# A change to a kernel

A Trainium2 kernel in Tile for eight cores. Each change is traced through the code before it is run; then its result is given, and at the end why.

## The inputs

From the reference program:

~~~python
kernel_name = 'mk_conv_preact_d1_conv_nchw128_9bf02f'
def setup_float32(seed: int = 0):
    np.random.seed(seed)
    _w = jnp.asarray
    def _rec_inputs():
        import jax
        import jax.numpy as jnp
        _gk = jax.random.key(0)
        x = -0.000296 + 1 * jax.random.normal(jax.random.fold_in(_gk, 1), (160, 128, 32, 32), jnp.float32)
        return x
    x = _rec_inputs()
    def _L0_conv_setup():
        import jax, jax.numpy as jnp
        import numpy as np
        N = 5
        IN_CH = 128
        OUT_CH = 128
        K = 3
        STRIDE = 1
        PAD = 1
        RES_DENOS = (3.0, 5.0)
        def _ste_floor(v):
            return v + jax.lax.stop_gradient(jnp.floor(v) - v)
        key = jax.random.key(0)
        kx, ku = jax.random.split(key)
        D = IN_CH * OUT_CH * K * K
        x = jax.random.normal(kx, (160, IN_CH, 32, 32), dtype=jnp.float32)
        U = jax.random.normal(ku, (N, D), dtype=jnp.float32) * jnp.sqrt(2.0 / D).astype(jnp.float32)
        return {'x': x, 'U': U}
    _L0_conv_all = _L0_conv_setup()
    _L0_conv_in = {k: v for k, v in _L0_conv_all.items() if k in ('U', )}
    del _L0_conv_all
    return {
        "x": x,
        "L0_conv_U": _L0_conv_in["U"],
    }
def setup_inputs():
    return {k: jnp.asarray(v).astype(jnp.bfloat16) for k, v in setup_float32(0).items()}
~~~

## The kernel

This version passes the check below.

~~~python
import concourse.bass as bass
import concourse.tile as tile
from concourse import mybir
from concourse.libnrt import get_dma_mask_from_physical, logical_to_physical_core_id, PhysicalAddress
from concourse.masks import make_identity
BF = mybir.dt.bfloat16
F32 = mybir.dt.float32
ET = mybir.EngineType
ALU = mybir.AluOpType
ACTF = mybir.ActivationFunctionType
AX = mybir.AxisListType
N_ARMS = 256
COUNTS = (4, 4, 5, 5, 5)
SLOTS = 3
MAGIC = 1.5 * 2.0**23
AHEAD = 6
def input_shard_spec():
    return {}
POS = [(s, p) for s in range(5) for p in range(COUNTS[s])]
FIRST = [sum(COUNTS[:s]) for s in range(5)]
N_POS = len(POS)
def image_of(rank, j):
    s, p = POS[j]
    shared = 7 * COUNTS[s]
    q = shared + p if rank == 0 else 7 * p + rank - 1
    if q >= 32:
        return None
    return 5 * q + s
OWN = sum(image_of(0, j) is not None for j in range(N_POS))
MSGS = [(j, h, 2 * j + h) for j in range(4) for h in range(2)]
MSGS += [(j, None, (1, 2, 4, 6, 8, 9)[j % 6]) for j in range(4, N_POS)]
N_SEM = 10
GROUPS = (((1,), (2,), (4,), (5, 6), (3,), (7,)), ((1, 2), (4, 5, 6), (3, 7)))
N_ARRIVED = len(GROUPS[0]) + len(GROUPS[1]) * (N_SEM - 1)
def groups_of(m):
    return GROUPS[min(m, 1)]
def sem_of(r, m):
    (g,) = [i for i, rs in enumerate(groups_of(m)) if r in rs]
    if m == 0:
        return g
    return len(GROUPS[0]) + g * (N_SEM - 1) + MSGS[m][2] - 1
def kernel(tc, ins, outs):
    nc = tc.nc
    x_d = ins["x"].rearrange("b c h w -> c b (h w)")
    u_d = ins["L0_conv_U"].rearrange("n (o k) -> n o k", o=128)
    u_flat = ins["L0_conv_U"].rearrange("n k -> (n k)")
    out_d = outs[0].rearrange("b c h w -> c b (h w)")
    share = 5 * 128 * 1152 // 8
    with (
        tc.sbuf_pool(name="keep", bufs=1) as keep,
        tc.sbuf_pool(name="work", bufs=3) as work,
        tc.psum_pool(name="ps_t", bufs=3) as ps_t,
        tc.psum_pool(name="ps_c", bufs=4) as ps_c,
        tc.psum_pool(name="ps_s", bufs=1) as ps_s,
        tc.manual_schedule(engines={ET.PE, ET.Activation, ET.DVE, ET.SP, ET.Pool}),
    ):
        recv = keep.tile([128, 7, SLOTS * 2048], BF, name="recv")
        every = keep.tile([2, 8, 1], F32, name="every")
        xt = [keep.tile([128, 2048], BF, name=f"x_{i}") for i in range((N_POS + 1) // 2)]
        def part(t, j, h=None):
            at = 1024 * (j % 2)
            return t[:, at : at + 1024] if h is None else t[:, at + 512 * h : at + 512 * h + 512]
        def xs(j, h=None):
            return part(xt[j // 2], j, h)
        ut = [keep.tile([128, 1152], BF, name=f"u_{s}") for s in range(5)]
        wt = [keep.tile([128, 9, 128], BF, name=f"w_{s}") for s in range(5)]
        xp = [keep.tile([128, 34, 34], BF, name=f"xp_{i}") for i in range(4)]
        piece = keep.tile([128, share // 128], BF, name="piece")
        with tc.collective(
            replica_groups=[list(range(8))],
            shared_outs=[recv[:], every[:]],
            sems=N_ARRIVED + SLOTS + 1,
        ) as cc:
            arrived = lambda r, m: cc.sems[sem_of(r, m)]
            ack = cc.sems[N_ARRIVED : N_ARRIVED + SLOTS]
            every_sem = cc.sems[N_ARRIVED + SLOTS]
            def load(items, ranged=False):
                for arm in tc.SwitchCoreId([ET.SP], n=N_ARMS):
                    r = arm.logical % 8
                    if ranged:
                        mine = u_flat[r * share : (r + 1) * share].rearrange("(p f) -> p f", p=128)
                        nc.sync.dma_start(out=piece[:], in_=mine)
                    for it in items:
                        if isinstance(it, tuple):
                            if r:
                                nc.sync.dma_start(out=ut[it[1]][:], in_=u_d[it[1]])
                        elif image_of(r, it) is not None:
                            nc.sync.dma_start(out=xs(it), in_=x_d[:, image_of(r, it), :])
            def target(it):
                return ut[it[1]][:] if isinstance(it, tuple) else xs(it)
            def gate(it):
                if it in scarce:
                    nc.vector.memset(target(it).bitcast(F32), 0.0)
                else:
                    nc.vector.memset(target(it)[:, :2], 0.0)
            load([0], ranged=True)
            nc.sync.dma_start(out=ut[0][:], in_=u_d[0])
            load([1])
            nc.sync.dma_start(out=ut[1][:], in_=u_d[1])
            warm = keep.tile([128, 512], BF, name="warm")
            nc.vector.memset(warm[:], 0.0)
            ones2 = keep.tile([2, 128], BF, name="ones2")
            nc.vector.memset(ones2[:], 1.0)
            half = keep.tile([128, 1], F32, name="half")
            nc.vector.memset(half[:], -0.5 + 2.0**-20)
            eps = keep.tile([128, 1], F32, name="eps")
            nc.vector.memset(eps[:], 1e-5)
            gmask = keep.tile([128, 128], F32, name="gmask")
            nc.vector.memset(gmask[:], 0.25)
            for t in xp:
                nc.vector.memset(t[:, 0:34:33, :], 0.0)
                nc.vector.memset(t[:, :, 0:34:33], 0.0)
            ident = keep.tile([128, 128], BF, name="ident")
            make_identity(nc, ident[:])
            ident15 = keep.tile([128, 128], BF, name="ident15")
            nc.vector.tensor_scalar(out=ident15[:], in0=ident[:], scalar1=15.0, scalar2=None, op0=ALU.mult)
            g3 = gmask[:].rearrange("p (g k) -> p g k", k=4)
            nc.gpsimd.affine_select(
                out=g3, in_=g3, pattern=[[-4, 32], [0, 4]], compare_op=ALU.is_ge,
                fill=0.0, base=0, channel_multiplier=1,
            )
            nc.gpsimd.affine_select(
                out=g3, in_=g3, pattern=[[4, 32], [0, 4]], compare_op=ALU.is_ge,
                fill=0.0, base=3, channel_multiplier=-1,
            )
            folds = [keep.tile([128, 360], BF, name=f"fold_{i}") for i in range(2)]
            part_mask = {}
            for n in (256, 512):
                part_mask[n] = keep.tile([128, 128], F32, name=f"gmask_{n}")
                nc.gpsimd.tensor_scalar(
                    out=part_mask[n][:], in0=gmask[:], scalar1=n / 1024, scalar2=0.0, op0=ALU.mult, op1=ALU.add
                )
            nc.gpsimd.memset(ut[2][:].bitcast(F32), 0.0)
            root = keep.tile([128, 1], F32, name="root")
            nc.scalar.activation(out=root[:], in_=eps[:], func=ACTF.Sqrt)
            def warm_up(n):
                for _ in range(n):
                    pd = ps_c.tile([128, 512], F32, name="ps")
                    nc.tensor.matmul(pd[:], lhsT=warm[:, :128], rhs=warm[:], start=True, stop=True)
            u3 = [u[:].rearrange("p (i t) -> p i t", t=9) for u in ut]
            turned, scaled = {}, {}
            def w_turn(s, c):
                pw = ps_t.tile([128, 3, 128], F32, name="pw")
                for t in range(3):
                    nc.tensor.matmul(pw[:, t, :], lhsT=u3[s][:, :, 3 * c + t], rhs=ident15[:], start=True, stop=True)
                turned[s, c] = pw
            def w_scale(s, a, b, on_dve=False):
                tf = work.tile([128, b - a, 128], F32, name="tf")
                src = turned[s, a // 3][:, a % 3 : a % 3 + b - a, :]
                if on_dve:
                    nc.vector.tensor_scalar(
                        out=tf[:], in0=src, scalar1=inv[:], scalar2=half[:], op0=ALU.mult, op1=ALU.add
                    )
                else:
                    nc.scalar.activation(out=tf[:], in_=src, func=ACTF.Identity, bias=half[:], scale=inv[:])
                scaled[s, a] = tf
            def w_round(s, a, b):
                tf = scaled.pop((s, a))
                nc.vector.tensor_scalar(
                    out=wt[s][:, a:b, :], in0=tf[:], scalar1=MAGIC, scalar2=-MAGIC, op0=ALU.add, op1=ALU.add
                )
            def bn(j, mv, i):
                st = work.tile([128, 2, 6], F32, name="st")
                for h in range(2):
                    nc.vector.bn_stats(out=st[:, h, :], in_=xs(j, h))
                nc.vector.bn_aggr(out=mv[:, i, :], in_=st[:])
                nc.vector.scalar_tensor_tensor(
                    out=mv[:, i, 1:2], in0=mv[:, i, 0:1], scalar=mv[:, i, 0:1], in1=mv[:, i, 1:2],
                    op0=ALU.mult, op1=ALU.add,
                )
            def spread(mv, n):
                pg = ps_s.tile([128, n, 2], F32, name="pt")
                nc.tensor.matmul(pg[:], lhsT=gmask[:], rhs=mv[:], start=True, stop=True)
                return pg
            junk = keep.tile([128, 1024], BF, name="junk")
            def sums(src, mv, i):
                n = src.shape[1]
                for k, func, scale in ((0, ACTF.Identity, 1.0 / 1024), (1, ACTF.Square, 1.0 / 32)):
                    nc.scalar.activation(
                        out=junk[:, :n], in_=src, func=func, scale=scale, accum_out=mv[:, i, k : k + 1]
                    )
            def group_mean(pg, n):
                gm = work.tile([128, n, 2], F32, name="gm")
                nc.vector.tensor_copy(out=gm[:], in_=pg[:])
                return gm
            def deviation(gm, n):
                var = work.tile([128, n], F32, name="var")
                for i in range(n):
                    nc.vector.scalar_tensor_tensor(
                        out=var[:, i : i + 1], in0=gm[:, i, 0:1], scalar=gm[:, i, 0:1], in1=gm[:, i, 1:2],
                        op0=ALU.mult, op1=ALU.subtract,
                    )
                nc.vector.tensor_scalar(
                    out=var[:], in0=var[:], scalar1=0.0, scalar2=-1.0, op0=ALU.min, op1=ALU.mult
                )
                std = work.tile([128, n], F32, name="std")
                nc.scalar.activation(out=std[:], in_=var[:], func=ACTF.Sqrt, bias=eps[:])
                return gm, std
            def scale_bias(gm, std, n):
                rstd = work.tile([128, n], F32, name="rstd")
                nc.vector.reciprocal(out=rstd[:], in_=std[:])
                nb = work.tile([128, n], F32, name="nb")
                nc.vector.scalar_tensor_tensor(
                    out=nb[:], in0=gm[:, :, 0], scalar=-1.0, in1=rstd[:], op0=ALU.mult, op1=ALU.mult
                )
                return [(rstd[:, i : i + 1], nb[:, i : i + 1]) for i in range(n)]
            def normalise(j, ab):
                nc.scalar.activation(
                    out=xp[j % len(xp)][:, 1:33, 1:33], in_=xs(j).rearrange("p (h w) -> p h w", w=32),
                    func=ACTF.Identity, bias=ab[1], scale=ab[0],
                )
            warm_up(8)
            mm = keep.tile([128, 2], BF, name="mm")
            for i, op in enumerate((ALU.max, ALU.min)):
                nc.vector.tensor_tensor(out=folds[i][:], in0=piece[:, :360], in1=piece[:, 360:], op=op)
            for i, op in enumerate((ALU.max, ALU.min)):
                nc.vector.tensor_reduce(out=mm[:, i : i + 1], in_=folds[i][:], axis=AX.X, op=op, negate=i == 1)
            def bn_part(j, src):
                st = keep.tile([128, 6], F32, name=f"st{j}")
                nc.vector.bn_stats(out=st[:], in_=src)
                return st
            st0 = bn_part(0, xs(0)[:, 768:])
            pt = ps_c.tile([2, 128], F32, name="ps")
            nc.tensor.matmul(pt[:], lhsT=mm[:], rhs=ident[:], start=True, stop=True)
            rm = keep.tile([2, 1], F32, name="rm")
            nc.vector.tensor_reduce(out=rm[:], in_=pt[:], axis=AX.X, op=ALU.max)
            cc.remote_dma_broadcast_einops(every[:], rm[:], remote_sem=every_sem, repeat="R p f -> S p R f")
            cc.wait_inc(every_sem, 16, acquire=[every[:]])
            scarce = [j for j in range(N_POS) if any(image_of(r, j) is None for r in range(8))] + [("u", 3), ("u", 4)]
            def clear(n):
                for _ in range(n):
                    nc.gpsimd.memset(target(scarce.pop(0)).bitcast(F32), 0.0)
            clear(8)
            gate(2)
            load(range(2, OWN))
            def bn_moments(st, j):
                mv = keep.tile([128, 1, 2], F32, name=f"mv{j}")
                nc.vector.bn_aggr(out=mv[:, 0, :], in_=st[:])
                nc.vector.scalar_tensor_tensor(
                    out=mv[:, 0, 1:2], in0=mv[:, 0, 0:1], scalar=mv[:, 0, 0:1], in1=mv[:, 0, 1:2],
                    op0=ALU.mult, op1=ALU.add,
                )
                return mv
            def spread_parts(act, dve, n):
                pg = ps_s.tile([128, 1, 2], F32, name="pt")
                nc.tensor.matmul(pg[:], lhsT=part_mask[n][:], rhs=dve[:], start=True, stop=False)
                nc.tensor.matmul(pg[:], lhsT=gmask[:], rhs=act[:], start=False, stop=True)
                return pg
            def square_up(src, mv, i, ks):
                n = src.shape[1]
                for k in ks:
                    nc.scalar.activation(
                        out=junk[:, :n], in_=src, func=(ACTF.Identity, ACTF.Square)[k], scale=(1.0 / 1024, 1.0 / 32)[k],
                        accum_out=mv[:, i, k : k + 1],
                    )
            act0 = keep.tile([128, 1, 2], F32, name="act0")
            act1 = keep.tile([128, 1, 2], F32, name="act1")
            square_up(xs(0)[:, :768], act0, 0, (0, 1))
            dve0 = bn_moments(st0, 0)
            st1 = bn_part(1, xs(1, 0))
            for c in range(2):
                w_turn(0, c)
            pg = spread_parts(act0, dve0, 256)
            w_turn(0, 2)
            warm_up(4)
            mean0 = keep.tile([128, 1], F32, name="mean0")
            nc.vector.tensor_copy(out=mean0[:], in_=pg[:, 0, 0:1])
            var0 = keep.tile([128, 1], F32, name="var0")
            nc.vector.scalar_tensor_tensor(
                out=var0[:], in0=mean0[:], scalar=mean0[:], in1=pg[:, 0, 1:2], op0=ALU.mult, op1=ALU.subtract,
            )
            nc.vector.tensor_scalar(out=var0[:], in0=var0[:], scalar1=0.0, scalar2=-1.0, op0=ALU.min, op1=ALU.mult)
            square_up(xs(1, 1), act1, 0, (0,))
            std0 = keep.tile([128, 1], F32, name="std0")
            nc.scalar.activation(out=std0[:], in_=var0[:], func=ACTF.Sqrt, bias=eps[:])
            square_up(xs(1, 1), act1, 0, (1,))
            dve1 = bn_moments(st1, 1)
            top = keep.tile([2, 1], BF, name="top")
            nc.vector.tensor_reduce(out=top[:], in_=every[:].rearrange("p r f -> p (r f)"), axis=AX.X, op=ALU.max)
            pr = ps_c.tile([128, 1], F32, name="ps")
            nc.tensor.matmul(pr[:], lhsT=ones2[:], rhs=top[:], start=True, stop=True)
            pg1 = spread_parts(act1, dve1, 512)
            warm_up(2)
            rstd0 = keep.tile([128, 1], F32, name="rstd0")
            nc.vector.reciprocal(out=rstd0[:], in_=std0[:])
            inv = keep.tile([128, 1], F32, name="inv")
            nc.vector.reciprocal(out=inv[:], in_=pr[:])
            def image_rows(j, a, b):
                return (
                    xp[j % len(xp)][:, 1 + a : 1 + b, 1:33],
                    xs(j)[:, 32 * a : 32 * b].rearrange("p (h w) -> p h w", w=32),
                )
            dst, src = image_rows(0, 0, 17)
            nc.vector.tensor_scalar(
                out=dst, in0=src, scalar1=mean0[:], scalar2=rstd0[:], op0=ALU.subtract, op1=ALU.mult
            )
            w_scale(0, 0, 1)
            w_scale(0, 1, 3)
            w_round(0, 0, 1)
            w_scale(0, 3, 4, on_dve=True)
            w_round(0, 1, 3)
            w_round(0, 3, 4)
            w_scale(0, 4, 6)
            gm1 = group_mean(pg1, 1)
            w_scale(0, 6, 9)
            w_round(0, 4, 6)
            box = {1: deviation(gm1, 1)}
            nb0 = keep.tile([128, 1], F32, name="nb0")
            nc.vector.scalar_tensor_tensor(
                out=nb0[:], in0=mean0[:], scalar=-1.0, in1=rstd0[:], op0=ALU.mult, op1=ALU.mult
            )
            w_round(0, 6, 9)
            s2 = keep.tile([128, 1], F32, name="s2")
            nc.vector.tensor_scalar(out=s2[:], in0=pr[:], scalar1=1.0 / 15.0, scalar2=None, op0=ALU.mult)
            dst, src = image_rows(0, 17, 32)
            nc.scalar.activation(out=dst, in_=src, func=ACTF.Identity, bias=nb0[:], scale=rstd0[:])
            norm = {}
            before = [[] for _ in range(2 * N_POS)]
            amid = [[] for _ in range(2 * N_POS)]
            after = [[] for _ in range(2 * N_POS)]
            def at(where, k, f, *a, **kw):
                where[k].append(lambda: f(*a, **kw))
            def measure(js):
                mv = box[js[0]] = work.tile([128, len(js), 2], F32, name="mv")
                bn(js[0], mv, 0)
                if len(js) > 1:
                    sums(xs(js[1]), mv, 1)
            def finish(js):
                box[js[0]] = deviation(group_mean(spread(box[js[0]], len(js)), len(js)), len(js))
            def settle(js):
                for j, ab in zip(js, scale_bias(*box[js[0]], len(js))):
                    norm[j] = ab
            def norm_late(j):
                normalise(j, norm[j])
            def measure_act(j):
                box[j] = work.tile([128, 1, 2], F32, name="mv")
                sums(xs(j), box[j], 0)
            at(before, 1, settle, [1])
            at(before, 1, norm_late, 1)
            at(before, 1, measure, [2])
            at(before, 1, measure_act, 3)
            for j in (2, 3):
                at(amid, j, finish, [j])
                at(before, j + 1, settle, [j])
                at(before, j + 1, norm_late, j)
            for j in range(4, N_POS, 2):
                js = [i for i in (j, j + 1) if i < N_POS]
                at(before, 2 * j - 5, measure, js)
                at(amid, 2 * j - 3, finish, js)
                at(before, 2 * j - 2, settle, js)
                at(before, 2 * j - 2, norm_late, j)
                if len(js) > 1:
                    at(before, 2 * j - 1, norm_late, j + 1)
            for s in range(1, 5):
                for c in range(3):
                    k = 2 * FIRST[s] - 6 + c
                    at(before, k, w_turn, s, c)
                    at(before, k, w_scale, s, 3 * c, 3 * c + 3)
                    at(before, k + 1, w_round, s, 3 * c, 3 * c + 3)
            early, late = [("u", 2), 8, 9, 10, 11, 12], [13, ("u", 3), 14, 15, 16, 17, 18, ("u", 4), 19, 20, 21, 22]
            for i, it in enumerate(early):
                at(after, i, gate, it)
            at(before, 8, load, early)
            for i, it in enumerate(late):
                at(after, 5 + i, gate, it)
            at(before, 18, load, late)
            for j in range(N_POS):
                s, _ = POS[j]
                pad = xp[j % len(xp)]
                for h in range(2):
                    for f in before[2 * j + h]:
                        f()
                    ps = ps_c.tile([128, 512], F32, name="ps")
                    for t in range(9):
                        if t == 5:
                            for f in amid[2 * j + h]:
                                f()
                        dy, dx = divmod(t, 3)
                        nc.tensor.matmul(
                            ps[:].rearrange("p (h w) -> p h w", w=32), lhsT=wt[s][:, t, :],
                            rhs=pad[:, 16 * h + dy : 16 * h + dy + 16, dx : dx + 32],
                            start=t == 0, stop=t == 8,
                        )
                    nc.vector.scalar_tensor_tensor(
                        out=xs(j, h), in0=ps[:], scalar=s2[:], in1=xs(j, h), op0=ALU.mult, op1=ALU.add
                    )
                    for f in after[2 * j + h]:
                        f()
            def columns(j, h, base=0):
                at = base + 1024 * (j % 2)
                return slice(at, at + 1024) if h is None else slice(at + 512 * h, at + 512 * h + 512)
            def slot(j):
                return j // 2 % SLOTS * 2048
            def step(v):
                return v[1] - v[0] if len(v) > 1 else 1
            def bank(j):
                return j // 2
            for arm in tc.SwitchCoreId([ET.Pool, ET.SP], n=N_ARMS):
                me = arm.logical % 8
                chip = arm.logical - me
                phys = lambda rank: PhysicalAddress.from_phys(
                    logical_to_physical_core_id(chip + rank, arm.node_id_4), node_id=arm.node_id_4
                )
                if me:
                    to = phys(0)
                    mask = get_dma_mask_from_physical(arm.pa.phys, to.phys)
                    owned = SLOTS - 1
                    for m, (j, h, _) in enumerate(MSGS):
                        if image_of(me, j) is None:
                            continue
                        if bank(j) > owned:
                            owned = bank(j)
                            cc.wait_inc(ack[owned % SLOTS], 1, block_collective=True)
                        cc.remote_dma(
                            recv[:, me - 1, columns(j, h, slot(j))], xt[j // 2][:, columns(j, h)],
                            remote_sem=arrived(me, m), pid=to.pnc, routing_id=to.rid, dma_engine_mask=mask,
                        )
                else:
                    cc.wait_entry_barrier(synchronizes=[recv[:]])
                    for m, (j, h, _) in enumerate(MSGS):
                        rows = slice(0, 1024) if h is None else slice(512 * h, 512 * h + 512)
                        if image_of(0, j) is not None:
                            nc.sync.dma_start(out=out_d[:, image_of(0, j), rows], in_=xs(j, h))
                        for g in groups_of(m):
                            rs = [r for r in g if image_of(r, j) is not None]
                            if rs:
                                cols = columns(j, h, slot(j))
                                mine = recv[:, rs[0] - 1 : rs[-1] : step(rs), cols]
                                count = sum(
                                    get_dma_mask_from_physical(phys(r).phys, arm.pa.phys).bit_count() for r in rs
                                )
                                cc.wait_inc(
                                    arrived(rs[0], m), count, acquire=[recv[:, r - 1, cols] for r in rs]
                                )
                                bs = [image_of(r, j) for r in rs]
                                nc.sync.dma_start(
                                    out=out_d[:, bs[0] : bs[-1] + 1 : step(bs), rows], in_=mine
                                )
                            if j % 2 == 0 or h == 0:
                                continue
                            for r in g:
                                if all(image_of(r, i) is None for i in range(N_POS) if bank(i) == bank(j) + SLOTS):
                                    continue
                                back = get_dma_mask_from_physical(arm.pa.phys, phys(r).phys)
                                at = slot(j)
                                cc.remote_sem_update(
                                    ack[bank(j) % SLOTS], pid=phys(r).pnc, routing_id=phys(r).rid,
                                    dma_engine_mask=back & -back, release=[recv[:, r - 1, at : at + 2048]],
                                )
~~~

## The check

Each version is built for the chip and then run in the instruction-level simulator with its race detector on. The run must end, and the outputs must be finite and agree with the reference within bounds. A version can fail by a data race, a semaphore race, a deadlock, NaN or inf, wrong values, a read of memory that it has not written, or a refusal by the build. The simulator fills memory that was never written with NaN and refuses most reads of bytes that still belong to an earlier tile. Tile gives a tile its slot at its first write; tiles of one tag take their slots in the order in which the code first writes them, while other ready work may be reordered; a deadlock over slots is found when the kernel is built.

## Change 1, to the kernel above

~~~diff
--- before.py
+++ after.py
@@ -125,7 +125,7 @@
             )
             folds = [keep.tile([128, 360], BF, name=f"fold_{i}") for i in range(2)]
             part_mask = {}
-            for n in (256, 512):
+            for n in (384, 512):
                 part_mask[n] = keep.tile([128, 128], F32, name=f"gmask_{n}")
                 nc.gpsimd.tensor_scalar(
                     out=part_mask[n][:], in0=gmask[:], scalar1=n / 1024, scalar2=0.0, op0=ALU.mult, op1=ALU.add
@@ -219,7 +219,7 @@
                 st = keep.tile([128, 6], F32, name=f"st{j}")
                 nc.vector.bn_stats(out=st[:], in_=src)
                 return st
-            st0 = bn_part(0, xs(0)[:, 768:])
+            st0 = bn_part(0, xs(0)[:, 640:])
             pt = ps_c.tile([2, 128], F32, name="ps")
             nc.tensor.matmul(pt[:], lhsT=mm[:], rhs=ident[:], start=True, stop=True)
             rm = keep.tile([2, 1], F32, name="rm")
@@ -230,7 +230,6 @@
             def clear(n):
                 for _ in range(n):
                     nc.gpsimd.memset(target(scarce.pop(0)).bitcast(F32), 0.0)
-            clear(8)
             gate(2)
             load(range(2, OWN))
             def bn_moments(st, j):
@@ -243,8 +242,8 @@
                 return mv
             def spread_parts(act, dve, n):
                 pg = ps_s.tile([128, 1, 2], F32, name="pt")
-                nc.tensor.matmul(pg[:], lhsT=part_mask[n][:], rhs=dve[:], start=True, stop=False)
-                nc.tensor.matmul(pg[:], lhsT=gmask[:], rhs=act[:], start=False, stop=True)
+                nc.tensor.matmul(pg[:], lhsT=gmask[:], rhs=act[:], start=True, stop=False)
+                nc.tensor.matmul(pg[:], lhsT=part_mask[n][:], rhs=dve[:], start=False, stop=True)
                 return pg
             def square_up(src, mv, i, ks):
                 n = src.shape[1]
@@ -255,65 +254,60 @@
                     )
             act0 = keep.tile([128, 1, 2], F32, name="act0")
             act1 = keep.tile([128, 1, 2], F32, name="act1")
-            square_up(xs(0)[:, :768], act0, 0, (0, 1))
+            def rows(j, a, b):
+                return (
+                    xp[j % len(xp)][:, 1 + a : 1 + b, 1:33],
+                    xs(j)[:, 32 * a : 32 * b].rearrange("p (h w) -> p h w", w=32),
+                )
+            def act_rows(j, a, b, scale, bias):
+                dst, src = rows(j, a, b)
+                nc.scalar.activation(out=dst, in_=src, func=ACTF.Identity, bias=bias, scale=scale)
+            square_up(xs(0)[:, :640], act0, 0, (0, 1))
             dve0 = bn_moments(st0, 0)
-            st1 = bn_part(1, xs(1, 0))
-            for c in range(2):
+            for c in range(3):
                 w_turn(0, c)
-            pg = spread_parts(act0, dve0, 256)
-            w_turn(0, 2)
-            warm_up(4)
-            mean0 = keep.tile([128, 1], F32, name="mean0")
-            nc.vector.tensor_copy(out=mean0[:], in_=pg[:, 0, 0:1])
-            var0 = keep.tile([128, 1], F32, name="var0")
-            nc.vector.scalar_tensor_tensor(
-                out=var0[:], in0=mean0[:], scalar=mean0[:], in1=pg[:, 0, 1:2], op0=ALU.mult, op1=ALU.subtract,
-            )
-            nc.vector.tensor_scalar(out=var0[:], in0=var0[:], scalar1=0.0, scalar2=-1.0, op0=ALU.min, op1=ALU.mult)
+            pg0 = spread_parts(act0, dve0, 384)
+            warm_up(1)
             square_up(xs(1, 1), act1, 0, (0,))
-            std0 = keep.tile([128, 1], F32, name="std0")
-            nc.scalar.activation(out=std0[:], in_=var0[:], func=ACTF.Sqrt, bias=eps[:])
-            square_up(xs(1, 1), act1, 0, (1,))
-            dve1 = bn_moments(st1, 1)
             top = keep.tile([2, 1], BF, name="top")
             nc.vector.tensor_reduce(out=top[:], in_=every[:].rearrange("p r f -> p (r f)"), axis=AX.X, op=ALU.max)
             pr = ps_c.tile([128, 1], F32, name="ps")
             nc.tensor.matmul(pr[:], lhsT=ones2[:], rhs=top[:], start=True, stop=True)
-            pg1 = spread_parts(act1, dve1, 512)
-            warm_up(2)
-            rstd0 = keep.tile([128, 1], F32, name="rstd0")
-            nc.vector.reciprocal(out=rstd0[:], in_=std0[:])
+            warm_up(6)
+            mean0 = keep.tile([128, 1], F32, name="mean0")
+            nc.vector.tensor_copy(out=mean0[:], in_=pg0[:, 0, 0:1])
+            var0 = keep.tile([128, 1], F32, name="var0")
+            nc.vector.scalar_tensor_tensor(
+                out=var0[:], in0=mean0[:], scalar=mean0[:], in1=pg0[:, 0, 1:2], op0=ALU.mult, op1=ALU.subtract
+            )
+            nc.vector.tensor_scalar(out=var0[:], in0=var0[:], scalar1=0.0, scalar2=-1.0, op0=ALU.min, op1=ALU.mult)
             inv = keep.tile([128, 1], F32, name="inv")
             nc.vector.reciprocal(out=inv[:], in_=pr[:])
-            def image_rows(j, a, b):
-                return (
-                    xp[j % len(xp)][:, 1 + a : 1 + b, 1:33],
-                    xs(j)[:, 32 * a : 32 * b].rearrange("p (h w) -> p h w", w=32),
-                )
-            dst, src = image_rows(0, 0, 17)
+            rstd0 = keep.tile([128, 1], F32, name="rstd0")
+            nc.gpsimd.tensor_scalar(
+                out=rstd0[:], in0=var0[:], scalar1=1e-5, scalar2=-0.5, op0=ALU.add, op1=ALU.pow
+            )
+            clear(8)
+            for c in range(3):
+                w_scale(0, 3 * c, 3 * c + 3)
+            square_up(xs(1, 1), act1, 0, (1,))
+            dst, src = rows(0, 0, 17)
             nc.vector.tensor_scalar(
                 out=dst, in0=src, scalar1=mean0[:], scalar2=rstd0[:], op0=ALU.subtract, op1=ALU.mult
             )
-            w_scale(0, 0, 1)
-            w_scale(0, 1, 3)
-            w_round(0, 0, 1)
-            w_scale(0, 3, 4, on_dve=True)
-            w_round(0, 1, 3)
-            w_round(0, 3, 4)
-            w_scale(0, 4, 6)
-            gm1 = group_mean(pg1, 1)
-            w_scale(0, 6, 9)
-            w_round(0, 4, 6)
-            box = {1: deviation(gm1, 1)}
+            w_round(0, 0, 3)
             nb0 = keep.tile([128, 1], F32, name="nb0")
             nc.vector.scalar_tensor_tensor(
                 out=nb0[:], in0=mean0[:], scalar=-1.0, in1=rstd0[:], op0=ALU.mult, op1=ALU.mult
             )
+            st1 = bn_part(1, xs(1, 0))
+            w_round(0, 3, 6)
             w_round(0, 6, 9)
+            dve1 = bn_moments(st1, 1)
             s2 = keep.tile([128, 1], F32, name="s2")
             nc.vector.tensor_scalar(out=s2[:], in0=pr[:], scalar1=1.0 / 15.0, scalar2=None, op0=ALU.mult)
-            dst, src = image_rows(0, 17, 32)
-            nc.scalar.activation(out=dst, in_=src, func=ACTF.Identity, bias=nb0[:], scale=rstd0[:])
+            act_rows(0, 17, 32, rstd0[:], nb0[:])
+            box = {}
             norm = {}
             before = [[] for _ in range(2 * N_POS)]
             amid = [[] for _ in range(2 * N_POS)]
@@ -335,8 +329,14 @@
             def measure_act(j):
                 box[j] = work.tile([128, 1, 2], F32, name="mv")
                 sums(xs(j), box[j], 0)
-            at(before, 1, settle, [1])
-            at(before, 1, norm_late, 1)
+            def finish_1():
+                box[1] = deviation(group_mean(spread_parts(act1, dve1, 512), 1), 1)
+            def settle_1():
+                ((scale, bias),) = scale_bias(*box[1], 1)
+                act_rows(1, 0, 17, scale, bias)
+                act_rows(1, 17, 32, scale, bias)
+            at(amid, 0, finish_1)
+            at(before, 1, settle_1)
             at(before, 1, measure, [2])
             at(before, 1, measure_act, 3)
             for j in (2, 3):
@@ -372,7 +372,7 @@
                         f()
                     ps = ps_c.tile([128, 512], F32, name="ps")
                     for t in range(9):
-                        if t == 5:
+                        if t == 6:
                             for f in amid[2 * j + h]:
                                 f()
                         dy, dx = divmod(t, 3)
~~~

### Trace

1. The diff, in order.
 - `part_mask` keys become (384, 512): tile `gmask_384` replaces `gmask_256`.
 - `st0` takes `xs(0)[:, 640:]`.
 - `clear(8)` leaves its place before `gate(2)`.
 - `spread_parts` swaps its two matmuls (tag `pt`, pool `ps_s`, one bank).
 - `rows` and `act_rows` are new; `image_rows` goes.
 - Image 0 setup is reordered: `w_turn` 0 to 2 together, `pg0`, `warm_up(1)`, `pr`, `warm_up(6)` (tag `ps`, 4 banks). `rstd0` now comes from Pool by `ALU.pow`; `std0` goes; `clear(8)` follows.
 - `w_scale` becomes three of three taps (tag `tf`, 3 slots), with rounds to match.
 - Image 1 statistics move: `st1`, `dve1` later, second `square_up` later, `finish_1` in `amid[0]`, `settle_1` in `before[1]`.
 - Amid work runs at t == 6.

2. Weights of the split for image 0. ACT sums `xs(0)[:, :640]` with scale 1/1024 and, for squares, (1/32)² = 1/1024. DVE takes 1024 − 640 = 384 columns, and `bn_moments` turns its variance into E[x²]. The mask is 0.25·384/1024, so the two matmuls add to the mean over 1024 columns and four channels. `spread_parts(act0, dve0, 384)` asks for the key that exists; image 1 asks for 512 with halves of 512. No weight is lost.

3. Does the swapped order break accumulation? The first matmul is now `gmask` on `act` with `start=True`, the second `part_mask[n]` on `dve` with `stop=True`. Same columns, same 128 partitions, and they are adjacent on PE. The Trainium skill (PSUM) says the first one clears the bits and overwrites, and the next adds. The sum is complete before `mean0` reads it. In `amid[0]` the conv group is open at the same moment, but in a `ps_c` bank, and a clear reaches only its own 2 KiB bank. The pools use 3 + 4 + 1 = 8 banks.

4. The move of `clear(8)` and `gate(2)`. For s = 0, `shared` is 28, so rank 0 has 28..31 and rank 7 at p = 3 has 27; likewise s = 1. For s ≥ 2 `shared` is 35 and rank 0 has none. `scarce` is therefore 8..22 and two `u` items; OWN = 8. `gate(2)` tests 2, which is in `scarce` neither before nor after popping. `clear(8)` still pops 8..15 before the main loop is written, so `gate(16)` still does the full memset and `gate(8)` the two-column one. Those Pool memsets run before `load(early)` at `before[8]`, or for 13..15 before `load(late)` at `before[18]`, only through Tile's dependencies on the same tiles: Pool memset, then DVE gate, then DMA. `load(range(2, OWN))` touches 2..7 and no cleared column. Every image that a rank does not hold is still initialised before it is measured.

5. The new Pool instruction: `nc.gpsimd.tensor_scalar(out=rstd0[:], in0=var0[:], scalar1=1e-5, scalar2=-0.5, op0=ALU.add, op1=ALU.pow)`. Operands are [128, 1] F32 in SBUF, so the ban on PSUM for Pool is met. The kernel already issues Pool `tensor_scalar` with two immediates. Whether `pow` is accepted there, the Trainium skill does not say; this remains a residual risk of refusal. Numerically, `var0` is min(mean² − E2, 0)·(−1), hence ≥ 0, and adding 1e-5 makes the base positive. No NaN arises, and the value is the same 1/sqrt(var + eps) as before.

6. Waits in a circle over Pool, DVE and ACT? DVE order: `dve0`, `top`, `mean0`, `var0`, `inv`, then the image rows that need `rstd0`. Pool order: the collective's part, the pow (needs `var0`), then memsets. ACT order: sums of image 0, the identity sum of image 1, three `w_scale` (need `inv` and `turned`), the square sum, `act_rows(0, 17, 32)` (needs `rstd0`, `nb0`). `inv` needs `pr`, which needs `top` and the `every` wait. `w_round(0, 0, 3)` needs the first `w_scale`, which needs `inv`, earlier on DVE, and `turned`. No edge goes backwards.

7. Slots. `pw`: three tiles of [128, 3, 128], 1536 bytes each, in 3 slots; each is freed by its `w_scale`, and the next turn is `before[2]`. `tf`: three tiles in three slots, freed by three rounds, so the three scales need no fourth. `ps`: `pr` stays live until `s2`, with six warm-up tiles after it. If slots rotate, the fourth of them waits for `s2`. Does `s2` need any later PE work? It follows `dve1`, the rounds and `nb0`, which need `pg0`, `pr`, and `w_turn` only, all before `warm_up(6)` on PE. So it is a stall at worst. `pt`: `pg0` is freed by `var0`, before `finish_1` writes the next.

8. Image 1. Is everything read by `finish_1` written? `act1` has column 0 from the first `square_up` and column 1 from the one after `w_scale`; `dve1` comes from `st1` over `xs(1, 0)`. All are traced before the main loop. At t == 6 of image 0's first half, PE runs the two `pt` matmuls, DVE copies, ACT takes the square root. `box = {}` is bound before; `finish_1` sets `box[1]`, and `before[1]` runs next. PE does not wait on the result until image 1, at k = 2. `settle_1` writes rows 0..16 and 17..31 into `xp[1]`, 32 rows in all, so the padding memset plus these cover the 34×34 tile. `norm[1]` is no longer read by anyone, since `norm_late` of 1 is gone. `xs(1)` is overwritten only by the conv of image 1, after all these reads.

9. Image 0's halves. The first conv half reads padded rows 0..17, that is image rows up to 16; DVE writes 0..16 by `rows(0, 0, 17)`. The second half reads up to padded 33; ACT writes image rows 17..31. The result store into `xs(0, 1)` comes after both reads, and the one into `xs(0, 0)` after DVE's, ordered by Tile's tracking of `xt[0]`; the two stored halves are written after `act_rows` in trace order.

10. Names. `rows` is later rebound as a slice in the arm for rank 0, and `act_rows` closes over it. All calls of `act_rows` happen in the setup and in `before[1]`, earlier than that rebinding, so the function is still found. `at` is rebound there in the same manner, after its last call. `image_rows` has no remaining caller, and the old `pg`, `pg1`, `gm1`, `std0` have no remaining reader.

11. Semaphores and space. The sends, acknowledgements and `every_sem` lines are unaltered. Only `std0` leaves `keep`, and `gmask_384` is as large as `gmask_256`, so no space grows. The w-quantisation uses the same `scalar1`, `half` and `inv` values, only on ACT for all taps.

12. Weighing. No race, cycle or missing write was found. The riskiest new access is the Pool power feeding `rstd0`; its base is made non-negative by `op0=ALU.min, op1=ALU.mult`, and its operands are SBUF F32. The next riskiest is the live `pr` under six warm-up tiles, closed by `s2` needing nothing from them. The remaining doubt is builder support for `pow` on Pool. A pass is forecast.

Verdict before the run: it passes the check (chance of passing: 84 in 100).

### Result

The version was refused by the build.

~~~text
AssertionError: tensor_scalar on nc.gpsimd: op0=add and op1=pow must each be one of bypass, add, subtract, mult, max, min, is_equal, is_gt, is_ge, is_le, is_lt, the Pool engine's TENSOR_SCALAR op set (neuron-cc: NCC_IXCG966 "Instruction engine check failed (Pool)"; a bit-vector op pair is a Vector-engine-only form there, NCC_IBIR766). not_equal and the bit-vector ops run on nc.vector.tensor_scalar; divide, pow, mod and abs_max on neither engine's tensor_scalar
~~~

## Trying a fix

Step 5 left open whether Pool takes `ALU.pow`. The message refuses op0=add with op1=pow in `tensor_scalar` on `nc.gpsimd`, the line that writes `rstd0`, and rules pow out on the Vector form too. ACT's Sqrt with `eps`, then DVE's reciprocal, must supply `rstd0`.

~~~diff
--- before.py
+++ after.py
@@ -284,8 +284,8 @@
             inv = keep.tile([128, 1], F32, name="inv")
             nc.vector.reciprocal(out=inv[:], in_=pr[:])
+            std0 = keep.tile([128, 1], F32, name="std0")
+            nc.scalar.activation(out=std0[:], in_=var0[:], func=ACTF.Sqrt, bias=eps[:])
             rstd0 = keep.tile([128, 1], F32, name="rstd0")
-            nc.gpsimd.tensor_scalar(
-                out=rstd0[:], in0=var0[:], scalar1=1e-5, scalar2=-0.5, op0=ALU.add, op1=ALU.pow
-            )
+            nc.vector.reciprocal(out=rstd0[:], in_=std0[:])
             clear(8)
             for c in range(3):
~~~

Both replacement instructions have forms that the passing kernel used for the same value, and `std0` takes back only the space that it had. ACT's root needs `var0`; DVE's reciprocal needs that root, and neither `var0` nor `inv` needs later ACT work, so no circle arises. The refusal may have hidden a fault in the moved image 1 statistics or in six warm-up tiles beside the live `pr`; both look sound, so a pass is likely. Chance of passing: 89 in 100.

The patched version passed the check.

The run confirms that with `ACTF.Sqrt` and `reciprocal` for `rstd0` the build accepts the version and the rest of change 1 passes; it was not run on a chip. The patch cures the fault and gives up the Pool root, so ACT takes the root before `w_scale`. "must supply" in the cause is too strong: the message bars pow from `tensor_scalar` on two engines, not this root from every other form.

## Why change 1 failed

The deciding rule is an op set: both ops of a Pool `tensor_scalar` must belong to it, whatever the operands' shape, memory or order. It comes from the message. Before the change the kernel kept inside it: its Pool `tensor_scalar`, for `part_mask`, multiplies and adds, and the root behind `rstd0` came from an ACT `ACTF.Sqrt` followed by a Vector `reciprocal`.

On a chip. The build refuses this version, so no program exists and nothing reaches a chip.

The trace in hindsight. Step 5 reached the deciding line and called it "a residual risk of refusal", but did not let it decide. Its support was that "The kernel already issues Pool `tensor_scalar` with two immediates". That instruction, for `part_mask`, uses `ALU.mult` and `ALU.add` and says nothing of `ALU.pow`, which the kernel before change 1 has nowhere. The new op was the one unproven op rule in the diff and deserved more weight than a verdict of 84 in 100 gave it. Step 12's forecast of a pass is what the run contradicts.

Step 4 is right: the eight pops take 8..15, 16 stays in `scarce`, and `gate(16)` keeps its full memset. Step 7's count of the fourth tile after `pr` holds if the four slots rotate. The patched version keeps both arrangements and passed, so neither stopped the build.

To carry over. When a change moves arithmetic to a Pool `tensor_scalar`, check each of `op0` and `op1` against that engine's op set; an existing Pool `tensor_scalar` with `mult` and `add` is no evidence for `pow`.
